# Masked expert attention followed by a four-layer causal transformer encoder

A Trainium2 kernel in raw Bass, and a series of changes to it. Each change is traced through the code, then its result is given.

The kernel runs an eight-head expert attention over 16 batch units and then a four-layer, sixteen-head causal encoder, with the units taking turns in two slots s. Every engine walks the step order that `plan.steps(n)` yields, and counting semaphores order the engines against each other. ScalarE writes the queries and keys to y, the DVE and Pool split them into hi and lo, and DMAs store the copies in the DRAM buffer split and stack them into kst and qbd. The PE then computes scores in mxp, from which the DVE takes negated row maxima, computes scores again for ScalarE's exponentials in probs, and multiplies these with the values in vst. The expert's result is kept in rest and added to the encoder's output at the end.

## The inputs

The reference program's inputs, by name, type and shape:

~~~text
L0_attn_x: float32 [16, 256, 128]
L0_attn_in_proj_w: float32 [4, 384, 128]
L0_attn_in_proj_b: float32 [4, 384]
L0_attn_out_proj_w: float32 [4, 128, 128]
L0_attn_out_proj_b: float32 [4, 128]
L0_attn_ffn1_w: float32 [4, 512, 128]
L0_attn_ffn1_b: float32 [4, 512]
L0_attn_ffn2_w: float32 [4, 128, 512]
L0_attn_ffn2_b: float32 [4, 128]
L0_attn_ln1_w: float32 [4, 128]
L0_attn_ln1_b: float32 [4, 128]
L0_attn_ln2_w: float32 [4, 128]
L0_attn_ln2_b: float32 [4, 128]
L0_attn_final_w: float32 [128]
L0_attn_final_b: float32 [128]
L0_ffn_router_prob: float32 [4, 256, 4]
L0_ffn_norm_w: float32 [128]
L0_ffn_norm_b: float32 [128]
L0_ffn_q_w: float32 [128, 128]
L0_ffn_q_b: float32 [128]
L0_ffn_k_w: float32 [128, 128]
L0_ffn_k_b: float32 [128]
L0_ffn_v_w: float32 [128, 128]
L0_ffn_v_b: float32 [128]
L0_ffn_o_w: float32 [128, 128]
L0_ffn_o_b: float32 [128]
~~~

## The kernel

This version passes the check below. Parts that the changes do not touch are left out, as marked.

~~~python
from contextlib import ExitStack
import numpy as np
import concourse.bass as bass
from concourse import mybir
F32 = mybir.dt.float32
F32R = mybir.dt.float32r
BF16 = mybir.dt.bfloat16
ALU = mybir.AluOpType
ACT = mybir.ActivationFunctionType
AX = mybir.AxisListType
P = 128
BATCH, T, D = 16, 256, 128
NT = T // P
LAYERS, FF = 4, 512
NF = FF // P
EPS = 1e-5
GROUPS = 4
CH = D // GROUPS
COPIES = 3
PARTS = ((0, 0, 1), (0, 1, 0))
ALIBI_ROW = 96
MAX_ROW = 127
MASKED = -1e30
QUARTER = BATCH // 4
OT_BANK = 2
A_Q, A_K, A_V, A_BV, A_BQ, A_BK, A_LNW, A_LNB, A_COLS = 0, 128, 256, 384, 512, 513, 514, 515, 516
C_O, C_BO, C_W1, C_W2, C_B2, C_LNW, C_LNB, C_B1, C_COLS = 0, 128, 256, 768, 1280, 1408, 1409, 1410, 1414
CF_COLS = 256
class Plan:
    def __init__(self, name, heads, causal, feed_forward, rounds):
        self.name, self.heads, self.causal, self.feed_forward, self.rounds = name, heads, causal, feed_forward, rounds
        self.dh = D // heads
        self.hg = heads // GROUPS
        self.scale = float(np.float32((self.dh if causal else D) ** -0.5))
        self.max_chunks = NT * self.hg // 2
        self.exp_chunks = 3 if causal else 2
        self.slot = 16 if causal else 32
        self.stack_dmas = self.hg + 1
        self.units = 2 * rounds
    def slot_steps(self, s, last_layer):
        def at(names, unit):
            return [(name, unit) for name in names.split()]
# ... lines 43 to 70 left out
        return out + (at("store", s - 2) if last_layer else [])
    def steps(self, n, last_layer=False):
        for step, off, *g in self.slot_steps(0, last_layer) + self.slot_steps(1, last_layer):
            u = 2 * n + off
            if not isinstance(n, int) or 0 <= u < self.units:
                yield step, u, off % 2, n + off // 2, g, off
EXPERT = Plan("F", 8, False, False, BATCH // 2)
FIRST_END = (LAYERS - 1) * BATCH // 2 + 1
ENCODER = Plan("L", 16, True, True, LAYERS * BATCH // 2)
class Semaphores:
    def __init__(self, sem, name):
# ... lines 82 to 120 left out
        self.c_gelu = sem(f"{name}_c_gelu")
        self.c_f2 = sem(f"{name}_c_f2")
        self.c_xb2 = sem(f"{name}_c_xb2")
        self.c_done = sem(f"{name}_c_done")
        self.wa = sem(f"{name}_wa")
        self.wc = sem(f"{name}_wc")
        self.wa_ok = sem(f"{name}_wa_ok")
        self.wc_ok = sem(f"{name}_wc_ok")
        self.parts = [sem(f"{name}_parts{s}") for s in range(2)]
        self.stk = [sem(f"{name}_stk{s}") for s in range(2)]
        self.nmax = [sem(f"{name}_nmax{s}") for s in range(2)]
def wait_past(eng, sem, value):
    if isinstance(value, int) and value <= 0:
        return
    eng.wait_ge(sem, value)
def settle(eng, passed):
    eng.sem_inc(passed, 1)
def rounds_of(eng, plan, body):
    body(-1)
    body(0)
    body(1)
    with eng.Fori(2, plan.rounds - 1) as n:
        body(n)
    body(plan.rounds - 1)
    body(plan.rounds)
def encoder_rounds(eng, body):
    body(-1)
    body(0)
    body(1)
    with eng.Fori(2, FIRST_END) as n:
        body(n)
    with eng.Fori(FIRST_END, ENCODER.rounds - 1) as n:
        body(n, last_layer=True)
    body(ENCODER.rounds - 1, last_layer=True)
    body(ENCODER.rounds, last_layer=True)
def build(nc, x_in, wa_l, wc_l, wa_f, wc_f, fin_w, rows_q, rows_k, rows_kf, seg_in, seg_out, out):
    with ExitStack() as ctx:
        def sb(name, shape, dt=F32):
            return ctx.enter_context(nc.sbuf_tensor(name, shape, dt))
        def ps(name, shape):
            return ctx.enter_context(nc.psum_tensor(name, shape, F32))
        def sem(name):
            return ctx.enter_context(nc.semaphore(name))
# ... lines 164 to 187 left out
        lo = sb("lo", [P, 2, 2 * T], F32R)
        negm = sb("negm", [P, 2, NT, 16])
        negt = sb("negt", [16, 2, NT, P], F32R)
        ost = sb("ost", [P, 2, 2, T])
        rec = sb("rec", [P, 2, 32])
        attn = sb("attn", [P, 2, NT, D])
        attnt = sb("attnt", [P, 2, T])
        xb = sb("xb", [P, 2, NT, D])
        xb2 = sb("xb2", [P, 2, NT, D])
        tmp = sb("tmp", [P, 2, NT, D])
        hid = sb("hid", [P, 2, NF, T])
        fo = sb("fo", [P, 2, NT, D])
        ident = sb("ident", [P, P])
        identb = sb("identb", [P, P], BF16)
        maskf = sb("maskf", [P, 2, P])
        maskb = sb("maskb", [P, 2, P], BF16)
        masktf = sb("masktf", [P, 4, P])
        masktb = sb("masktb", [P, 4, P], BF16)
        split = {p.name: nc.dram_tensor(f"split_{p.name}", [2, 2, p.hg, COPIES, p.dh, GROUPS * T], F32,
                                        kind="Internal").ap() for p in (EXPERT, ENCODER)}
        dense = [ps("dense0", [P, 512]), ps("dense1", [P, 512])]
        mxp = ps("mxp", [P, 3, 512])
        exp_ps = ps("exp_ps", [P, 2, 512])
        pvp = ps("pvp", [P, 512])
        s_x = [sem(f"s_x{k}") for k in range(4)]
        s_w = sem("s_w")
        s_init = sem("s_init")
        s_zero = sem("s_zero")
        s_initv = sem("s_initv")
# ... lines 217 to 233 left out
        S = {p.name: Semaphores(sem, p.name) for p in (EXPERT, ENCODER)}
# ... lines 235 to 239 left out
        def _(sp):
            xv = x_in.rearrange("b (t p) d -> p b t d", p=P)
            for k in range(4):
                sp.dma_start(rest[:, 4 * k:4 * k + 4, :, :], xv[:, 4 * k:4 * k + 4, :, :]).then_inc(s_x[k], 16)
            for dst, src in ((wa["F"], wa_f), (wc["F"], wc_f), (fin, fin_w), (seg_rows, seg_in), (seg_cols, seg_out)):
                sp.dma_start(dst[:], src).then_inc(s_w, 16)
            for dst, src in zip(constant, (rows_kf, rows_k, rows_q)):
                sp.dma_start(dst, src).then_inc(s_rows, 16)
            def keep_parts(plan, q, u, r, s):
                wait_past(sp, q.stk[s], 16 * plan.stack_dmas * r)
                settle(sp, passed_sp)
                for part, ready, source in ((0, q.a_hi, hi), (1, q.a_lo, lo)):
                    sp.wait_ge(ready, u + 1)
                    for qk in range(2):
                        for copy in range(COPIES):
                            if PARTS[qk][copy] == part:
                                dst = split[plan.name][s, qk, :, copy].rearrange("i d (g t) -> i (d g) t", t=T)
                                sp.dma_start(dst, source[:, s, qk * T:(qk + 1) * T].bitcast(F32)).then_inc(q.parts[s], 16)
            def stack_queries_and_keys(plan, q, u, r, s):
                sc = split[plan.name][s]
                sp.wait_ge(q.parts[s], 16 * 2 * COPIES * (r + 1))
                settle(sp, passed_sp)
                wait_past(sp, q.b_s, plan.exp_chunks * GROUPS * (u - 1))
                settle(sp, passed_sp)
                rows = COPIES * plan.dh
                sp.dma_start(kst[plan.name][0:plan.hg * rows, s, :, :].bitcast(F32),
                             sc[1].rearrange("i c d (g t) -> (i c d) g t", t=T)).then_inc(q.stk[s], 16)
                qd = qbd[plan.name][:, s].bitcast(F32).rearrange("p (g i) t -> p g i t", g=GROUPS)
                for i in range(plan.hg):
                    sp.dma_start(qd[i * rows:(i + 1) * rows, :, i, :],
                                 sc[0, i].rearrange("c d (g t) -> (c d) g t", t=T)).then_inc(q.stk[s], 16)
            def share(plan, q, step, u, s, r):
                if step == "qk+":
                    keep_parts(plan, q, u, r, s)
                elif step == "stack+":
                    stack_queries_and_keys(plan, q, u, r, s)
                elif step == "negt+":
                    sp.wait_ge(q.b_negt, u + 1)
                    sp.dma_start(qbd[plan.name][MAX_ROW:MAX_ROW + 1, s, :, :].bitcast(F32),
                                 negt[0:plan.heads, s, :, :].bitcast(F32)).then_inc(q.nmax[s], 16)
            def expert_round(n):
                for step, u, s, r, *_ in EXPERT.steps(n):
                    share(EXPERT, S["F"], step, u, s, r)
# ... lines 283 to 287 left out
            def load_a(layer):
                sp.wait_ge(q.a_vst, BATCH * layer)
                settle(sp, passed_sp)
                sp.dma_start(wa["L"][:], wa_l[layer]).then_inc(q.wa, 16)
                sp.wait_ge(q.wa, 16 * (layer + 1))
                settle(sp, passed_sp)
            def load_c(layer):
                sp.wait_ge(q.c_done, BATCH * (layer + 1))
                settle(sp, passed_sp)
                sp.dma_start(wc["L"][:], wc_l[layer]).then_inc(q.wc, 16)
                sp.wait_ge(q.wc, 16 * (layer + 1))
                settle(sp, passed_sp)
            ov = out.rearrange("b (t p) d -> b p t d", p=P)
            def encoder_round(n, first_of=None, last_of=None, last_layer=False):
                for step, u, s, r, *_ in ENCODER.steps(n, last_layer):
                    share(ENCODER, q, step, u, s, r)
# ... lines 304 to 312 left out
                    if step == "op":
                        if first_of is not None and s == 0:
                            load_c(first_of)
                        sp.sem_inc(q.wc_ok, 1)
            def layer_rounds(layer, last=False):
                with sp.Fori(1, per - 1) as j:
                    encoder_round(per * layer + j, last_layer=last)
                encoder_round(per * layer + per - 1, last_of=None if last else layer, last_layer=last)
# ... lines 321 to 328 left out
                layer_rounds(layer)
            encoder_round(per * (LAYERS - 1), first_of=LAYERS - 1)
            layer_rounds(LAYERS - 1, last=True)
            encoder_round(per * LAYERS, last_layer=True)
            for s in range(2):
                sp.wait_ge(s_store[s], 16 * (BATCH // 2 + 1))
        @block.gpsimd
        def _(pool):
            pool.memset(ident[:], 0.0).then_inc(s_init, 1)
            pool.memset(maskf[:], 0.0).then_inc(s_init, 1)
            pool.memset(half[:], -0.5).then_inc(s_init, 1)
            pool.memset(masktf[:], 0.0).then_inc(s_init, 1)
            pool.wait_ge(s_init, 4)
            pool.affine_select(out=ident[:], in_=ident[:], compare_op=ALU.not_equal, fill=1.0, base=0,
                               pattern=[[-1, P]], channel_multiplier=1).then_inc(s_init, 1)
            pool.affine_select(out=maskf[:], in_=maskf[:], compare_op=ALU.is_ge, fill=MASKED, base=0,
                               pattern=[[0, 2], [-1, P]], channel_multiplier=1).then_inc(s_init, 1)
            pool.affine_select(out=masktf[:], in_=masktf[:], compare_op=ALU.is_ge, fill=MASKED, base=0,
                               pattern=[[0, 4], [1, P]], channel_multiplier=-1).then_inc(s_init, 1)
            pool.wait_ge(s_init, 7)
            pool.tensor_copy(identb[:], ident[:]).then_inc(s_init, 1)
            pool.tensor_copy(maskb[:], maskf[:]).then_inc(s_init, 1)
            pool.tensor_copy(masktb[:], masktf[:]).then_inc(s_init, 1)
            def inverse_deviation_of_quarter(k, count):
                rows_ = slice(k * QUARTER * NT, (k + 1) * QUARTER * NT)
                pool.wait_ge(s_mv, count)
                pool.tensor_scalar(veps_all[:, rows_], mv_all[:, rows_, 1], EPS, None, ALU.add).then_inc(s_eps, 1)
                pool.wait_ge(s_eps, count)
                pool.tensor_tensor(rstd_all[:, rows_], veps_all[:, rows_], half[:, rows_], ALU.pow).then_inc(s_rstd, 1)
            def inverse_deviation(q, stage, u, s):
                k = "AC".index(stage)
                ready, eps, done = (q.a_mv, q.a_eps, q.a_rstd) if stage == "A" else (q.c_mv, q.c_eps, q.c_rstd)
                pool.wait_ge(ready, u + 1)
                settle(pool, passed_pool)
                pool.tensor_scalar(veps[:, k, s, :], mv[:, k, s, :, 1], EPS, None, ALU.add).then_inc(eps, 1)
                pool.wait_ge(eps, u + 1)
                pool.tensor_tensor(rstd[:, k, s, :], veps[:, k, s, :], half[:, 0:NT], ALU.pow).then_inc(done, 1)
            def steps(plan, n, last_layer=False):
                q = S[plan.name]
                for step, u, s, r, g, _ in plan.steps(n, last_layer):
                    if step == "ln":
                        inverse_deviation(q, "A", u, s)
                    elif step == "end":
                        b = u - (LAYERS - 1) * BATCH
                        pool.wait_ge(s_end_mv, b + 1)
                        settle(pool, passed_pool)
                        pool.tensor_scalar(veps[:, 2, s, :], mv[:, 2, s, :, 1], EPS, None, ALU.add).then_inc(s_end_eps, 1)
                        pool.wait_ge(s_end_eps, b + 1)
                        settle(pool, passed_pool)
                        pool.tensor_tensor(rstd[:, 2, s, :], veps[:, 2, s, :], half[:, 0:NT], ALU.pow)\
                            .then_inc(s_end_rstd, 1)
                        bias = fin[:, 1, :].unsqueeze(1).to_broadcast([P, NT, D])
                        pool.tensor_tensor(rest[:, b, :, :], rest[:, b, :, :], bias, ALU.add).then_inc(s_end_rest, 1)
                    elif step == "end+":
                        b = u - (LAYERS - 1) * BATCH
                        weight = fin[:, 0, :].unsqueeze(1).to_broadcast([P, NT, D])
                        pool.wait_ge(s_end_norm, b + 1)
                        settle(pool, passed_pool)
                        pool.tensor_tensor(tmp[:, s, :, :], tmp[:, s, :, :], weight, ALU.mult).then_inc(s_end_scaled, 1)
                        pool.wait_ge(s_end_scaled, b + 1)
                        pool.wait_ge(s_end_rest, b + 1)
                        pool.wait_ge(s_store[s], 16 * (b // 2 + 1))
                        settle(pool, passed_pool)
                        pool.tensor_tensor(fo[:, s, :, :], tmp[:, s, :, :], rest[:, b, :, :], ALU.add).then_inc(s_final, 1)
                    elif step == "qk+":
                        pool.wait_ge(q.a_hi, u + 1)
                        wait_past(pool, q.parts[s], 16 * 2 * COPIES * r)
                        pool.tensor_tensor(lo[:, s, :], y[:, s, :], hi[:, s, :].bitcast(F32), ALU.subtract)\
                            .then_inc(q.a_lo, 1)
                    elif step == "op":
                        if plan.causal:
                            bt = u % BATCH
                            pool.wait_ge(q.c_done, u + 1)
                            pool.wait_ge(q.wc_ok, u + 1)
                            wait_past(pool, q.c_add, u - 1)
                            settle(pool, passed_pool)
                            for t in range(NT):
                                last = pool.tensor_tensor(xb[:, s, t, :], state[:, bt, t, :], wc["L"][:, C_BO:C_BO + D], ALU.add)
                            last.then_inc(q.c_xb, 1)
                        else:
                            pool.wait_ge(s_norm, u + 1)
                            wait_past(pool, q.c_done, u - 1)
                            settle(pool, passed_pool)
                            pool.tensor_tensor(xb[:, s, :, :], state[:, u, :, :], rest[:, u, :, :], ALU.add)\
                                .then_inc(q.c_xb, 1)
                    elif step == "op+" and plan.feed_forward:
                        inverse_deviation(q, "C", u, s)
                        wait_past(pool, q.c_done, BATCH + u - 1)
                        settle(pool, passed_pool)
                        for t in range(NT):
                            last = pool.tensor_tensor(xb2[:, s, t, :], state[:, u % BATCH, t, :], wc["L"][:, C_B2:C_B2 + D], ALU.add)
                        last.then_inc(q.c_xb2, 1)
# ... lines 421 to 423 left out
            pool.wait_ge(s_zero, 3)
            pool.memset(vst["F"][:, :, :, :, :, 16:17], 1.0).then_inc(s_init, 1)
            pool.memset(vst["L"][:, :, :, 0, :, 8:9], 1.0).then_inc(s_init, 1)
            pool.memset(vst["L"][:, :, :, 1, :, 24:25], 1.0).then_inc(s_init, 1)
            for k in range(4):
                inverse_deviation_of_quarter(k, k + 1)
            pool.wait_ge(s_w, 16 * 5)
            rounds_of(pool, EXPERT, lambda n: steps(EXPERT, n))
            pool.wait_ge(S["F"].c_done, BATCH)
            pool.sem_inc(s_final, 2)
            for s in range(2):
                pool.sem_inc(s_store[s], 16)
            encoder_rounds(pool, lambda n, last_layer=False: steps(ENCODER, n, last_layer))
        @block.vector
        def _(dve):
            dve.memset(qbd["L"][0:ALIBI_ROW, :, :, :].bitcast(F32), 0.0).then_inc(s_initv, 1)
            def statistics_of_quarter(source, k, count):
                rows_ = range(k * QUARTER * NT, (k + 1) * QUARTER * NT)
                for r in rows_:
                    last = dve.bn_stats(stats_all[:, r, :], source[:, r // NT, r % NT, :])
                last.then_inc(s_stats, 1)
                dve.wait_ge(s_stats, count)
                settle(dve, passed_dve)
                for r in rows_:
                    last = dve.bn_aggr(mv_all[:, r, :], stats_all[:, r, :])
                last.then_inc(s_mv, 1)
            def first_norm(k):
                dve.wait_ge(s_rstd, k + 1)
                for b in range(k * QUARTER, (k + 1) * QUARTER):
                    for t in range(NT):
                        r = b * NT + t
                        last = dve.tensor_scalar(state[:, b, t, :], rest[:, b, t, :], mv_all[:, r, 0:1],
                                                 rstd_all[:, r:r + 1], ALU.subtract, ALU.mult)
                    last.then_inc(s_norm, 1)
# ... lines 458 to 464 left out
            dve.wait_ge(s_w, 16 * 5)
            def statistics(q, stage, u, s, source):
                k = "AC".index(stage)
                done, ready = (q.a_stats, q.a_mv) if stage == "A" else (q.c_stats, q.c_mv)
                settle(dve, passed_dve)
                for t in range(NT):
                    last = dve.bn_stats(stats[:, k, s, t, :], source[:, t, :])
                last.then_inc(done, 1)
                dve.wait_ge(done, u + 1)
                settle(dve, passed_dve)
                for t in range(NT):
                    last = dve.bn_aggr(mv[:, k, s, t, :], stats[:, k, s, t, :])
                last.then_inc(ready, 1)
            def normalise(q, stage, u, s, source):
                k = "AC".index(stage)
                rstd_ready, used, done = (q.a_rstd, q.a_xt, q.a_xn) if stage == "A" else (q.c_rstd, q.c_xt2, q.c_xn2)
                dve.wait_ge(rstd_ready, u + 1)
                wait_past(dve, used, u - 1)
                for t in range(NT):
                    last = dve.tensor_scalar(xn[:, k, s, t, :], source[:, t, :], mv[:, k, s, t, 0:1],
                                             rstd[:, k, s, t:t + 1], ALU.subtract, ALU.mult)
                last.then_inc(done, 1)
            def high_parts(q, u, r, s):
                dve.wait_ge(q.a_y, 2 * (u + 1))
                wait_past(dve, q.parts[s], 16 * 2 * COPIES * r)
                dve.tensor_copy(hi[:, s, :], y[:, s, :]).then_inc(q.a_hi, 1)
            def place_values(plan, q, u, s):
                dve.wait_ge(q.a_v, u + 1)
                wait_past(dve, q.b_pv, GROUPS * (u - 1))
                bias = wa[plan.name][:, A_BV:A_BV + D]
                halves = 2 if plan.causal else 1
                for h in range(halves):
                    width = D // halves
                    for t in range(NT):
                        i0 = dense[0][:, t * D + h * width:t * D + (h + 1) * width].rearrange("p (h d) -> p h d", d=plan.dh)
                        i1 = bias[:, h * width:(h + 1) * width].rearrange("p (h d) -> p h d", d=plan.dh)
                        o = vst[plan.name][:, s, t, h, :, plan.slot * h:plan.slot * h + plan.dh]
                        last = dve.tensor_tensor(o, i0, i1, ALU.add)
                last.then_inc(q.a_vst, 1)
            def maxima(plan, q, u, s, g, ch):
                c = plan.max_chunks * (GROUPS * u + g) + ch
                qt, pair = ch % NT, ch // NT
                dve.wait_ge(q.b_max, c + 1)
                if g == 0 and ch == 0:
                    wait_past(dve, q.b_nt, u - 1)
                keys = P if plan.causal and qt == 0 else T
                h0 = plan.hg * g + 2 * pair
                dve.tensor_reduce(negm[:, s, qt, h0:h0 + 2],
                                  mxp[:, (plan.max_chunks * g + ch) % 3, :].rearrange("p (h t) -> p h t", h=2)[:, :, 0:keys],
                                  AX.X, ALU.max, negate=True).then_inc(q.b_red, 1)
            def divide_by_sums(plan, q, u, s):
                slots = P // plan.slot * 4
                v = mxp[:, OT_BANK, :].rearrange("p (a c) -> p a c", c=plan.slot)
                dve.wait_ge(q.c_ot, u + 1)
                dve.reciprocal(rec[:, s, 0:slots], v[:, :, plan.dh]).then_inc(q.c_rec, 1)
                dve.wait_ge(q.c_rec, u + 1)
                wait_past(dve, q.c_at, u - 1)
                r = rec[:, s, 0:slots].unsqueeze(2).to_broadcast([P, slots, plan.dh])
                o = attn[:, s, :, :].rearrange("p t (a d) -> p (t a) d", d=plan.dh)
                dve.tensor_tensor(o, v[:, :, 0:plan.dh], r, ALU.mult).then_inc(q.c_attn, 1)
            def steps(plan, n, last_layer=False):
                q = S[plan.name]
                for step, u, s, r, g, _ in plan.steps(n, last_layer):
# ... lines 528 to 551 left out
                    elif step == "pv+":
                        dve.wait_ge(q.b_pv, GROUPS * (u + 1))
                        wait_past(dve, q.c_ot, u - 1)
                        dve.tensor_copy(ost[:, s, :, :].rearrange("p r t -> p (r t)"), pvp[:, :]).then_inc(q.c_ost, 1)
# ... lines 556 to 561 left out
                    elif step == "op+":
                        projected = dense[0][:, 0:T].rearrange("p (t d) -> p t d", t=NT)
                        dve.wait_ge(q.c_op, u + 1)
                        if plan.feed_forward:
                            dve.wait_ge(q.c_xb, u + 1)
                            dve.tensor_tensor(state[:, bt, :, :], projected, xb[:, s, :, :], ALU.add).then_inc(q.c_add, 1)
                            dve.wait_ge(q.c_add, u + 1)
                            statistics(q, "C", u, s, state[:, bt])
                        else:
                            bias = wc["F"][:, C_BO:C_BO + D].unsqueeze(1).to_broadcast([P, NT, D])
                            dve.tensor_tensor(tmp[:, s, :, :], projected, bias, ALU.add).then_inc(q.c_add, 1)
                            dve.wait_ge(q.c_add, u + 1)
                            dve.tensor_tensor(tmp[:, s, :, :], tmp[:, s, :, :], seg_cols[:], ALU.mult).then_inc(q.c_add2, 1)
                            dve.wait_ge(q.c_add2, u + 1)
                            dve.wait_ge(q.c_xb, u + 1)
                            dve.tensor_tensor(rest[:, bt, :, :], tmp[:, s, :, :], xb[:, s, :, :], ALU.add).then_inc(q.c_done, 1)
                    elif step == "end":
                        b = u - (LAYERS - 1) * BATCH
# ... lines 580 to 599 left out
                    elif step == "f2+":
                        dve.wait_ge(q.c_f2, u + 1)
                        dve.wait_ge(q.c_xb2, u + 1)
                        dve.tensor_tensor(state[:, bt, :, :], dense[0][:, 0:T].rearrange("p (t d) -> p t d", t=NT),
                                          xb2[:, s, :, :], ALU.add).then_inc(q.c_done, 1)
            rounds_of(dve, EXPERT, lambda n: steps(EXPERT, n))
            dve.wait_ge(S["F"].c_done, BATCH)
# ... lines 607 to 609 left out
        def _(act):
            act.wait_ge(s_rows, 16 * 3)
            for s in range(2):
                for stack, source in zip((kst["F"], kst["L"], qbd["L"]), constant):
                    act.activation(stack[ALIBI_ROW:P, s, :, :].rearrange("p h t -> p (h t)"), source, ACT.Copy)                       .then_inc(s_rounded, 1)
            act.wait_ge(s_w, 16 * 5)
            def steps(plan, n):
                q = S[plan.name]
                for step, u, s, r, g, _ in plan.steps(n):
                    if step == "xt+":
                        w = wa[plan.name]
                        act.wait_ge(q.a_xt, u + 1)
                        wait_past(act, q.a_v, u - 1)
                        act.activation(xnt[:, 0, s, :], dense[1][:, 0:T], ACT.Identity, bias=w[:, A_LNB:A_LNB + 1],
                                       scale=w[:, A_LNW:A_LNW + 1]).then_inc(q.a_xnt, 1)
                    elif step == "qk+":
                        w = wa[plan.name]
                        act.wait_ge(q.a_qk, u + 1)
                        wait_past(act, q.a_lo, u - 1)
                        for k, col in enumerate((A_BQ, A_BK)):
                            act.activation(y[:, s, k * T:(k + 1) * T], dense[1][:, k * T:(k + 1) * T], ACT.Identity,
                                           bias=w[:, col:col + 1]).then_inc(q.a_y, 1)
                    elif step == "exp":
                        G, ch = GROUPS * u + g[0], g[1]
                        if ch == 0:
                            wait_past(act, q.b_pv, G - GROUPS + 1)
                        act.wait_ge(q.b_s, plan.exp_chunks * G + ch + 1)
                        act.activation(probs[:, g[0], ch, :], exp_ps[:, (plan.exp_chunks * g[0] + ch) % 2, :], ACT.Exp,
                                       scale=plan.scale).then_inc(q.b_exp, 1)
                    elif step == "at+" and plan.causal:
                        act.wait_ge(q.c_at, u + 1)
                        wait_past(act, q.c_op, u - 1)
                        act.activation(attnt[:, s, :], dense[1][:, 0:T], ACT.Copy).then_inc(q.c_attnt, 1)
                    elif step == "xt2+":
                        w = wc["L"]
                        act.wait_ge(q.c_xt2, u + 1)
                        wait_past(act, q.c_f1, 2 * (u - 1))
                        act.activation(xnt[:, 1, s, :], dense[0][:, 0:T], ACT.Identity, bias=w[:, C_LNB:C_LNB + 1],
                                       scale=w[:, C_LNW:C_LNW + 1]).then_inc(q.c_xn2t, 1)
                    elif step == "f1+":
                        wait_past(act, q.c_f2, u - 1)
                        for f in range(NF):
                            if f % 2 == 0:
                                act.wait_ge(q.c_f1, 2 * u + f // 2 + 1)
                            act.activation(hid[:, s, f, :], dense[f // 2][:, (f % 2) * T:(f % 2 + 1) * T], ACT.Gelu,
                                           bias=wc["L"][:, C_B1 + f:C_B1 + f + 1]).then_inc(q.c_gelu, 1)
            rounds_of(act, EXPERT, lambda n: steps(EXPERT, n))
            act.wait_ge(S["F"].c_done, BATCH)
            rounds_of(act, ENCODER, lambda n: steps(ENCODER, n))
        @block.tensor
        def _(pe):
            def transposes(out_bank, sources, done):
                for k, src in enumerate(sources):
                    width = src.shape[0]
                    last = pe.transpose(out_bank[0:src.shape[1], k * width:(k + 1) * width], src, ident[:, :])
                last.then_inc(done, 1)
            def steps(plan, n, read):
                q = S[plan.name]
                def dense_job(bank, sem, count, unit_offset):
                    if read[bank] is not None:
                        before, per_round, constant = read[bank]
                        pe.wait_ge(before, per_round * n + constant)
                    read[bank] = (sem, 2 * count, count * (unit_offset + 1))
                for step, u, s, r, g, off in plan.steps(n):
# ... lines 674 to 679 left out
                    elif step == "qk":
                        w = wa[plan.name]
                        pe.wait_ge(q.a_xnt if plan.causal else q.a_mask, u + 1)
                        dense_job(1, q.a_y, 2, off)
                        for k, col in enumerate((A_Q, A_K)):
# ... lines 685 to 694 left out
                    elif step == "max":
                        ch = g[1]
                        if g == [0, 0]:
                            pe.wait_ge(q.stk[s], 16 * plan.stack_dmas * (r + 1))
                        k_unit = plan.max_chunks * g[0] + ch
                        bank = k_unit % 3
                        if k_unit >= 3:
                            pe.wait_ge(q.b_red, plan.max_chunks * GROUPS * u + k_unit - 2)
                        if k_unit == OT_BANK:
                            wait_past(pe, q.c_attn, u - 1)
                        qt, pair = ch % NT, ch // NT
                        for k in range(2):
                            h = plan.hg * g[0] + 2 * pair + k
                            last = pe.matmul(mxp[:, bank, k * T:(k + 1) * T],
                                             qbd[plan.name][0:MAX_ROW, s, h, qt * P:(qt + 1) * P],
                                             kst[plan.name][0:MAX_ROW, s, g[0], :],
                                             start=(k == 0), stop=True, skip_group_check=True)
                        if plan.causal:
                            o = mxp[:, bank, :].rearrange("p (h t) -> p h t", h=2)[:, :, qt * P:(qt + 1) * P]
                            last = pe.matmul(o, identb[:, :], maskb[:, :, :], start=False, stop=True,
                                             skip_group_check=True)
                        last.then_inc(q.b_max, 1)
                    elif step == "negt":
                        pe.wait_ge(q.b_red, GROUPS * plan.max_chunks * (u + 1))
                        dense_job(1, q.b_negt, 1, off)
                        transposes(dense[1], [negm[:, s, t, 0:plan.heads] for t in range(NT)], q.b_nt)
                    elif step == "exp":
                        ch, h0 = g[1], plan.hg * g[0]
                        if g == [0, 0]:
                            pe.wait_ge(q.nmax[s], 16 * (r + 1))
                        bank = (plan.exp_chunks * g[0] + ch) % 2
                        wait_past(pe, q.b_exp, plan.exp_chunks * (GROUPS * u + g[0]) + ch - 1)
                        if not plan.causal:
                            kt, rhs = ch, qbd["F"][:, s, h0:h0 + 2, :]
                        elif ch < 2:
# ... lines 730 to 740 left out
                    elif step == "pv":
                        G = GROUPS * u + g[0]
# ... lines 743 to 747 left out
                        for kt in range(NT):
                            for i in range(plan.hg):
                                if plan.causal:
                                    col, lead = i, half_ == 0 and kt == 0
                                    q0 = P * kt
                                    src = (probs[:, g[0], i // 2, (i % 2) * T:(i % 2 + 1) * T] if kt == 0 else
                                           probs[:, g[0], 2, i * P:(i + 1) * P])
                                    v = vst["L"][:, s, kt, half_, 4 * region + i, :]
                                    fin_ = half_ == 1 and kt == NT - 1
                                else:
                                    col, lead, q0 = 2 * half_ + i, kt == 0, 0
                                    src = probs[:, g[0], kt, i * T:(i + 1) * T]
                                    v = vst["F"][:, s, kt, 0, 4 * region + col, :]
                                    fin_ = kt == NT - 1
                                last = pe.matmul(pvp[32 * col:32 * col + 32, region * T + q0:(region + 1) * T], v, src,
                                                 start=lead, stop=fin_, skip_group_check=True,
                                                 tile_position=(0, 32 * col))
                        last.then_inc(q.b_pv, 1)
                    elif step == "ot":
                        pe.wait_ge(q.c_ost, u + 1)
                        transposes(mxp[:, OT_BANK, :], [ost[:, s, r, t * P:(t + 1) * P] for t in range(NT) for r in range(2)], q.c_ot)
                    elif step == "at":
                        pe.wait_ge(q.c_attn, u + 1)
# ... lines 771 to 803 left out
            def run(plan):
                read = [None, None]
                def body(n):
                    steps(plan, n, read)
                    for k in range(2):
                        if read[k] is not None:
                            before, per_round, constant = read[k]
                            read[k] = (before, per_round, constant - per_round)
                rounds_of(pe, plan, body)
            pe.wait_ge(s_init, 13)
            pe.wait_ge(s_initv, 1)
            pe.wait_ge(s_rounded, 6)
            pe.wait_ge(s_w, 16 * 5)
            run(EXPERT)
            pe.wait_ge(S["F"].c_done, BATCH)
            run(ENCODER)
def constant_rows():
    slopes = (2.0 ** -(2.0 ** -(np.log2(ENCODER.heads) - 3))) ** np.arange(1, ENCODER.heads + 1)
    slopes = slopes.astype(np.float32)
    bias = (slopes[:, None] * np.arange(T, dtype=np.float32)[None] / np.float32(ENCODER.scale)).astype(np.float32)
    high = (bias.view(np.uint32) & np.uint32(0xFFFFF000)).view(np.float32)
    low = bias - high
    n = P - ALIBI_ROW
    rq = np.zeros((n, GROUPS, ENCODER.hg, T), np.float32)
    rk = np.zeros((n, GROUPS, T), np.float32)
    for i in range(ENCODER.hg):
# ... lines 830 to 836 left out
def segments():
    experts = 4
    keep = np.arange(D)[:, None] < (D // 2 ** (np.arange(T) // (T // experts)))[None]
    keep = keep.astype(np.float32)
    return keep, np.ascontiguousarray(keep.T.reshape(NT, P, D).transpose(1, 0, 2))
def kernel(**inputs):
    import concourse.bacc as bacc
    from concourse.bass_utils import run_bass_kernel_spmd
    g = {k: np.asarray(v) for k, v in inputs.items()}
    def rows(v):
        return np.broadcast_to(v[None], (P, v.shape[0]))
    head = np.arange(D).reshape(2, 2, 4, ENCODER.dh)
    v_order = head.transpose(1, 0, 2, 3).reshape(-1)
    o_order = head.transpose(0, 2, 1, 3).reshape(-1)
    def by_stack(plan):
        return np.arange(D).reshape(GROUPS, plan.hg, plan.dh).transpose(1, 2, 0).reshape(-1)
    order, order_f = by_stack(ENCODER), by_stack(EXPERT)
    wa, wc = [], []
    for l in range(LAYERS):
        w, b = g["L0_attn_in_proj_w"][l], g["L0_attn_in_proj_b"][l]
        wa.append(np.concatenate([
            w[0:D][order].T, w[D:2 * D][order].T, w[2 * D:][v_order].T, rows(b[2 * D:][v_order]),
            b[0:D][order][:, None], b[D:2 * D][order][:, None], g["L0_attn_ln1_w"][l][:, None], g["L0_attn_ln1_b"][l][:, None]], 1))
        w2 = g["L0_attn_ffn2_w"][l].T.reshape(NF, P, D).transpose(1, 0, 2).reshape(P, -1)
        wc.append(np.concatenate([
            g["L0_attn_out_proj_w"][l].T[o_order], rows(g["L0_attn_out_proj_b"][l]), g["L0_attn_ffn1_w"][l].T, w2,
            rows(g["L0_attn_ffn2_b"][l]), g["L0_attn_ln2_w"][l][:, None], g["L0_attn_ln2_b"][l][:, None],
            g["L0_attn_ffn1_b"][l].reshape(NF, P).T], 1))
    wa_f = np.concatenate([
        g["L0_ffn_q_w"][order_f].T, g["L0_ffn_k_w"][order_f].T, g["L0_ffn_v_w"].T, rows(g["L0_ffn_v_b"]),
# ... lines 867 to 876 left out
    for name, a in named.items():
        a = np.ascontiguousarray(a)
        arrays[f"in_{name}"] = a
        args.append(nc.dram_tensor(f"in_{name}", a.shape, mybir.dt.from_np(a.dtype), kind="ExternalInput").ap())
    result = nc.dram_tensor("out_0", (BATCH, T, D), F32, kind="ExternalOutput").ap()
# ... lines 882 to 885 left out
~~~

## The check

Each version is built for the chip and then run in the instruction-level simulator with its race detector on. The run must end, and the outputs must be finite and agree with the reference within bounds. A version can fail by a data race (a PSUM bank conflict among them), a semaphore race, a deadlock, NaN or inf, wrong values, a read of memory that it has not written, or a refusal by the build. The simulator fills memory that was never written with NaN and refuses most reads of bytes that still belong to an earlier tile.

## Change 1, to the kernel above

~~~diff
--- before.py
+++ after.py
@@ -127,6 +127,7 @@
         self.wa_ok = sem(f"{name}_wa_ok")
         self.wc_ok = sem(f"{name}_wc_ok")
         self.parts = [sem(f"{name}_parts{s}") for s in range(2)]
+        self.lo_parts = [sem(f"{name}_lo_parts{s}") for s in range(2)]
         self.stk = [sem(f"{name}_stk{s}") for s in range(2)]
         self.nmax = [sem(f"{name}_nmax{s}") for s in range(2)]
 def wait_past(eng, sem, value):
@@ -248,16 +249,17 @@
             def keep_parts(plan, q, u, r, s):
                 wait_past(sp, q.stk[s], 16 * plan.stack_dmas * r)
                 settle(sp, passed_sp)
-                for part, ready, source in ((0, q.a_hi, hi), (1, q.a_lo, lo)):
-                    sp.wait_ge(ready, u + 1)
-                    for qk in range(2):
-                        for copy in range(COPIES):
-                            if PARTS[qk][copy] == part:
-                                dst = split[plan.name][s, qk, :, copy].rearrange("i d (g t) -> i (d g) t", t=T)
-                                sp.dma_start(dst, source[:, s, qk * T:(qk + 1) * T].bitcast(F32)).then_inc(q.parts[s], 16)
+                sp.wait_ge(q.a_hi, u + 1)
+                for qk in range(2):
+                    for copy in range(COPIES):
+                        if PARTS[qk][copy] == 0:
+                            dst = split[plan.name][s, qk, :, copy].rearrange("i d (g t) -> (d g) i t", t=T)
+                            sp.dma_start(dst, hi[:, s, qk * T:(qk + 1) * T].bitcast(F32)).then_inc(q.parts[s], 16)
             def stack_queries_and_keys(plan, q, u, r, s):
                 sc = split[plan.name][s]
-                sp.wait_ge(q.parts[s], 16 * 2 * COPIES * (r + 1))
+                sp.wait_ge(q.parts[s], 16 * 4 * (r + 1))
+                settle(sp, passed_sp)
+                sp.wait_ge(q.lo_parts[s], 16 * 2 * (r + 1))
                 settle(sp, passed_sp)
                 wait_past(sp, q.b_s, plan.exp_chunks * GROUPS * (u - 1))
                 settle(sp, passed_sp)
@@ -392,9 +394,15 @@
                         pool.tensor_tensor(fo[:, s, :, :], tmp[:, s, :, :], rest[:, b, :, :], ALU.add).then_inc(s_final, 1)
                     elif step == "qk+":
                         pool.wait_ge(q.a_hi, u + 1)
-                        wait_past(pool, q.parts[s], 16 * 2 * COPIES * r)
+                        wait_past(pool, q.lo_parts[s], 16 * 2 * r)
                         pool.tensor_tensor(lo[:, s, :], y[:, s, :], hi[:, s, :].bitcast(F32), ALU.subtract)\
                             .then_inc(q.a_lo, 1)
+                        wait_past(pool, q.stk[s], 16 * plan.stack_dmas * r)
+                        pool.wait_ge(q.a_lo, u + 1)
+                        settle(pool, passed_pool)
+                        for qk in range(2):
+                            dst = split[plan.name][s, qk, :, PARTS[qk].index(1)].rearrange("i d (g t) -> (d g) i t", t=T)
+                            pool.dma_start(dst, lo[:, s, qk * T:(qk + 1) * T].bitcast(F32)).then_inc(q.lo_parts[s], 16)
                     elif step == "op":
                         if plan.causal:
                             bt = u % BATCH
@@ -486,7 +494,7 @@
                 last.then_inc(done, 1)
             def high_parts(q, u, r, s):
                 dve.wait_ge(q.a_y, 2 * (u + 1))
-                wait_past(dve, q.parts[s], 16 * 2 * COPIES * r)
+                wait_past(dve, q.parts[s], 16 * 4 * r)
                 dve.tensor_copy(hi[:, s, :], y[:, s, :]).then_inc(q.a_hi, 1)
             def place_values(plan, q, u, s):
                 dve.wait_ge(q.a_v, u + 1)
~~~

The change moves the DMAs of lo to the Pool queue with their own semaphore lo_parts, and writes both parts into split through a "(d g) i t" view. Two things are to be checked: whether that view matches the row order by_stack gives hi and lo, and whether the waits on a_lo, stk and lo_parts order Pool's DMAs against every other use of lo and split.

`by_stack` reshapes the 128 features to `(GROUPS, plan.hg, plan.dh)` and transposes by `(1, 2, 0)`, so partition (i * dh + d) * 4 + g of hi and lo holds row i, d, g. The view `(d g) i t` pairs partition (d * 4 + g) * hg + i with that row. In the expert, partition 1 holds feature 32 and is written to i = 1, d = 0, g = 0, the row of feature 16. Head 0's sixteen rows take partitions 8 * d, which hold features 0, 2, up to 30: half of them belong to head 1.

The waits are in order. SP's four DMAs add 64 to `parts` and Pool's two add 32 to `lo_parts`, the amounts awaited per round. Pool rewrites lo after 32 * r, and issues its DMAs after `a_lo` and `stk`.

`stack_queries_and_keys` still reads split by i, d and g. Queries and keys are shuffled alike, but each head's score now sums features of other heads, while the values keep their own order. The attention weights come out finite and wrong in both plans.

Verdict: it gives wrong values.

Result: the version gave wrong values.

~~~text
output 0 (16, 256, 128): relative error 1.202e+00 (under 2e-2 is asked for); farthest at (5, 63, 12): -165.4944610595703 for 32.71648406982422
~~~

## Change 2, to the kernel above

This one passes the check and is taken as given; a later change starts from it.

~~~diff
--- before.py
+++ after.py
@@ -486,7 +486,7 @@
                 last.then_inc(done, 1)
             def high_parts(q, u, r, s):
                 dve.wait_ge(q.a_y, 2 * (u + 1))
-                wait_past(dve, q.parts[s], 16 * 2 * COPIES * r)
+                wait_past(dve, q.parts[s], 16 * 4 * r)
                 dve.tensor_copy(hi[:, s, :], y[:, s, :]).then_inc(q.a_hi, 1)
             def place_values(plan, q, u, s):
                 dve.wait_ge(q.a_v, u + 1)
~~~

## Change 3, on top of change 2

~~~diff
--- before.py
+++ after.py
@@ -127,6 +127,7 @@
         self.wa_ok = sem(f"{name}_wa_ok")
         self.wc_ok = sem(f"{name}_wc_ok")
         self.parts = [sem(f"{name}_parts{s}") for s in range(2)]
+        self.lo_parts = [sem(f"{name}_lo_parts{s}") for s in range(2)]
         self.stk = [sem(f"{name}_stk{s}") for s in range(2)]
         self.nmax = [sem(f"{name}_nmax{s}") for s in range(2)]
 def wait_past(eng, sem, value):
@@ -248,16 +249,17 @@
             def keep_parts(plan, q, u, r, s):
                 wait_past(sp, q.stk[s], 16 * plan.stack_dmas * r)
                 settle(sp, passed_sp)
-                for part, ready, source in ((0, q.a_hi, hi), (1, q.a_lo, lo)):
-                    sp.wait_ge(ready, u + 1)
-                    for qk in range(2):
-                        for copy in range(COPIES):
-                            if PARTS[qk][copy] == part:
-                                dst = split[plan.name][s, qk, :, copy].rearrange("i d (g t) -> i (d g) t", t=T)
-                                sp.dma_start(dst, source[:, s, qk * T:(qk + 1) * T].bitcast(F32)).then_inc(q.parts[s], 16)
+                sp.wait_ge(q.a_hi, u + 1)
+                for qk in range(2):
+                    for copy in range(COPIES):
+                        if PARTS[qk][copy] == 0:
+                            dst = split[plan.name][s, qk, :, copy].rearrange("i d (g t) -> i (d g) t", t=T)
+                            sp.dma_start(dst, hi[:, s, qk * T:(qk + 1) * T].bitcast(F32)).then_inc(q.parts[s], 16)
             def stack_queries_and_keys(plan, q, u, r, s):
                 sc = split[plan.name][s]
-                sp.wait_ge(q.parts[s], 16 * 2 * COPIES * (r + 1))
+                sp.wait_ge(q.parts[s], 16 * 4 * (r + 1))
+                settle(sp, passed_sp)
+                sp.wait_ge(q.lo_parts[s], 16 * 2 * (r + 1))
                 settle(sp, passed_sp)
                 wait_past(sp, q.b_s, plan.exp_chunks * GROUPS * (u - 1))
                 settle(sp, passed_sp)
@@ -392,9 +394,15 @@
                         pool.tensor_tensor(fo[:, s, :, :], tmp[:, s, :, :], rest[:, b, :, :], ALU.add).then_inc(s_final, 1)
                     elif step == "qk+":
                         pool.wait_ge(q.a_hi, u + 1)
-                        wait_past(pool, q.parts[s], 16 * 2 * COPIES * r)
+                        wait_past(pool, q.lo_parts[s], 16 * 2 * r)
                         pool.tensor_tensor(lo[:, s, :], y[:, s, :], hi[:, s, :].bitcast(F32), ALU.subtract)\
                             .then_inc(q.a_lo, 1)
+                        wait_past(pool, q.stk[s], 16 * plan.stack_dmas * r)
+                        pool.wait_ge(q.a_lo, u + 1)
+                        settle(pool, passed_pool)
+                        for qk in range(2):
+                            dst = split[plan.name][s, qk, :, PARTS[qk].index(1)].rearrange("i d (g t) -> i (d g) t", t=T)
+                            pool.dma_start(dst, lo[:, s, qk * T:(qk + 1) * T].bitcast(F32)).then_inc(q.lo_parts[s], 16)
                     elif step == "op":
                         if plan.causal:
                             bt = u % BATCH
~~~

The change issues the DMAs of lo from the Pool queue with their own semaphore lo_parts, leaving parts to count the four DMAs of hi. Two things are to be checked: whether stack_queries_and_keys starts only after all six copies in split have landed, and whether Pool's waits on stk, a_lo and lo_parts protect lo and split without closing a cycle of waits.

PARTS gives four copies of hi and two of lo per unit. SP's DMAs add 64 to `q.parts[s]`, Pool's add 32 to `q.lo_parts[s]`, and `stack_queries_and_keys` waits for `16 * 4 * (r + 1)` and `16 * 2 * (r + 1)`. Both queues start the slot's next copies behind `q.stk[s]`, so no later increment can fill these totals. By the Trainium skill's DMA page the full count means landed data: all six copies are in split.

`wait_past(pool, q.lo_parts[s], 16 * 2 * r)` precedes the subtraction that rewrites lo, `pool.wait_ge(q.a_lo, u + 1)` the DMAs that read it, and `stk` at 48 * r or 80 * r their writes to split. `high_parts` awaits `16 * 4 * r`, exactly the earlier hi DMAs.

The awaited stack DMAs are those of unit u - 2. SP issues them before `keep_parts` of u, which awaits the same count on the same queue. They need Pool's lo DMAs of u - 2, already issued ahead on Pool's queue, and `b_s` of unit u - 4. Each new wait points back in the common step order, so no circle closes.

Verdict: it passes the check.

Result: the version passed the check.

## Change 4, on top of change 3

~~~diff
--- before.py
+++ after.py
@@ -200,8 +200,8 @@
         fo = sb("fo", [P, 2, NT, D])
         ident = sb("ident", [P, P])
         identb = sb("identb", [P, P], BF16)
-        maskf = sb("maskf", [P, 2, P])
-        maskb = sb("maskb", [P, 2, P], BF16)
+        band = sb("band", [P, T])
+        masked = sb("masked", [P, T])
         masktf = sb("masktf", [P, 4, P])
         masktb = sb("masktb", [P, 4, P], BF16)
         split = {p.name: nc.dram_tensor(f"split_{p.name}", [2, 2, p.hg, COPIES, p.dh, GROUPS * T], F32,
@@ -337,19 +337,18 @@
         @block.gpsimd
         def _(pool):
             pool.memset(ident[:], 0.0).then_inc(s_init, 1)
-            pool.memset(maskf[:], 0.0).then_inc(s_init, 1)
+            pool.memset(band[:], 0.0).then_inc(s_init, 1)
             pool.memset(half[:], -0.5).then_inc(s_init, 1)
             pool.memset(masktf[:], 0.0).then_inc(s_init, 1)
             pool.wait_ge(s_init, 4)
             pool.affine_select(out=ident[:], in_=ident[:], compare_op=ALU.not_equal, fill=1.0, base=0,
                                pattern=[[-1, P]], channel_multiplier=1).then_inc(s_init, 1)
-            pool.affine_select(out=maskf[:], in_=maskf[:], compare_op=ALU.is_ge, fill=MASKED, base=0,
-                               pattern=[[0, 2], [-1, P]], channel_multiplier=1).then_inc(s_init, 1)
+            pool.affine_select(out=band[:, P:T], in_=band[:, P:T], compare_op=ALU.is_ge, fill=MASKED, base=0,
+                               pattern=[[-1, P]], channel_multiplier=1).then_inc(s_init, 1)
             pool.affine_select(out=masktf[:], in_=masktf[:], compare_op=ALU.is_ge, fill=MASKED, base=0,
                                pattern=[[0, 4], [1, P]], channel_multiplier=-1).then_inc(s_init, 1)
             pool.wait_ge(s_init, 7)
             pool.tensor_copy(identb[:], ident[:]).then_inc(s_init, 1)
-            pool.tensor_copy(maskb[:], maskf[:]).then_inc(s_init, 1)
             pool.tensor_copy(masktb[:], masktf[:]).then_inc(s_init, 1)
             def inverse_deviation_of_quarter(k, count):
                 rows_ = slice(k * QUARTER * NT, (k + 1) * QUARTER * NT)
@@ -444,6 +443,7 @@
             encoder_rounds(pool, lambda n, last_layer=False: steps(ENCODER, n, last_layer))
         @block.vector
         def _(dve):
+            dve.wait_ge(s_init, 7)
             dve.memset(qbd["L"][0:ALIBI_ROW, :, :, :].bitcast(F32), 0.0).then_inc(s_initv, 1)
             def statistics_of_quarter(source, k, count):
                 rows_ = range(k * QUARTER * NT, (k + 1) * QUARTER * NT)
@@ -517,6 +517,14 @@
                     wait_past(dve, q.b_nt, u - 1)
                 keys = P if plan.causal and qt == 0 else T
                 h0 = plan.hg * g + 2 * pair
+                if plan.causal:
+                    settle(dve, passed_dve)
+                    scores = mxp[:, (plan.max_chunks * g + ch) % 3, :].rearrange("p (h t) -> p h t", h=2)
+                    for h in range(2):
+                        last = dve.tensor_tensor_reduce(masked[:, 0:keys], scores[:, h, 0:keys], band[:, T - keys:T], -1.0,
+                                                        -MASKED, ALU.add, ALU.min, negm[:, s, qt, h0 + h:h0 + h + 1])
+                    last.then_inc(q.b_red, 1)
+                    return
                 dve.tensor_reduce(negm[:, s, qt, h0:h0 + 2],
                                   mxp[:, (plan.max_chunks * g + ch) % 3, :].rearrange("p (h t) -> p h t", h=2)[:, :, 0:keys],
                                   AX.X, ALU.max, negate=True).then_inc(q.b_red, 1)
@@ -717,10 +725,6 @@
                                              qbd[plan.name][0:MAX_ROW, s, h, qt * P:(qt + 1) * P],
                                              kst[plan.name][0:MAX_ROW, s, g[0], :],
                                              start=(k == 0), stop=True, skip_group_check=True)
-                        if plan.causal:
-                            o = mxp[:, bank, :].rearrange("p (h t) -> p h t", h=2)[:, :, qt * P:(qt + 1) * P]
-                            last = pe.matmul(o, identb[:, :], maskb[:, :, :], start=False, stop=True,
-                                             skip_group_check=True)
                         last.then_inc(q.b_max, 1)
                     elif step == "negt":
                         pe.wait_ge(q.b_red, GROUPS * plan.max_chunks * (u + 1))
@@ -818,7 +822,7 @@
                             before, per_round, constant = read[k]
                             read[k] = (before, per_round, constant - per_round)
                 rounds_of(pe, plan, body)
-            pe.wait_ge(s_init, 13)
+            pe.wait_ge(s_init, 12)
             pe.wait_ge(s_initv, 1)
             pe.wait_ge(s_rounded, 6)
             pe.wait_ge(s_w, 16 * 5)
~~~

The change replaces the causal mask matmul with a tensor_tensor_reduce that adds band to the scores, writes masked and reduces into negm. Two things are to be checked: whether successive writes of masked by the DVE are ordered against each other, and whether the band slice, the scale of -1.0 and the minimum from -MASKED give the negated causal maximum for both query tiles.

In the causal branch `for h in range(2)` issues two `tensor_tensor_reduce` instructions, and both have `masked[:, 0:keys]` as output. In the first chunk, g = 0 and ch = 0, keys is 128, so both write columns 0 to 127. The h = 0 instruction carries no increment, since `last.then_inc(q.b_red, 1)` is attached to h = 1 alone. `settle` is a bare `sem_inc` ahead of the loop, and the wait on `q.b_max` stands ahead of both writes. When h = 1 writes, nothing has reported the h = 0 write of the same bytes. Consecutive chunks share the fault, but this pair is met first.

`band` is zero apart from MASKED at t > p in columns 128 to 255. The query tiles read `band[:, 128:256]` and `band[:, 0:256]`, and the minimum of negated sums from 1e30 is the negated causal maximum.

A chip would not be harmed: masked is never read, and each reduction fills its own column of negm. The check nevertheless counts two unordered writes of masked as a data race.

Verdict: it fails with a data race.

Result: the version failed with a data race.

~~~text
RaceCondition: Single-core race (core 0)
WRITE(masked) without proper synchronization with prior op WRITE(masked) which is DVE instruction #528, but this WRITE is only synchronized with DVE instructions through #525.
Prior Instruction I-2363 : DVE TENSOR_TENSOR_REDUCE_ADD_MIN out=[dt.float32@masked_set:[[256, 128], [1, 128]], dt.float32@negm_set:[[64, 128], [1, 1]]] in=[dt.float32@mxp_set:[[1536, 128], [1, 128]], dt.float32@band_set+128:[[256, 128], [1, 128]], 1000000000000000000000000000000, -1] isa_opcode=174 verify=True op_name=TENSOR_TENSOR_REDUCE_ADD_MIN rd1_en=True subdim=0 shape=CustomDveShape.TTSS imm2=0.0 row=1 perf_max=0 stateful=False 
[cut]
~~~

## Change 5, on top of change 3

~~~diff
--- before.py
+++ after.py
@@ -253,7 +253,7 @@
                 for qk in range(2):
                     for copy in range(COPIES):
                         if PARTS[qk][copy] == 0:
-                            dst = split[plan.name][s, qk, :, copy].rearrange("i d (g t) -> i (d g) t", t=T)
+                            dst = split[plan.name][s, qk, :, copy].rearrange("i d (g t) -> (d g) i t", t=T)
                             sp.dma_start(dst, hi[:, s, qk * T:(qk + 1) * T].bitcast(F32)).then_inc(q.parts[s], 16)
             def stack_queries_and_keys(plan, q, u, r, s):
                 sc = split[plan.name][s]
@@ -401,7 +401,7 @@
                         pool.wait_ge(q.a_lo, u + 1)
                         settle(pool, passed_pool)
                         for qk in range(2):
-                            dst = split[plan.name][s, qk, :, PARTS[qk].index(1)].rearrange("i d (g t) -> i (d g) t", t=T)
+                            dst = split[plan.name][s, qk, :, PARTS[qk].index(1)].rearrange("i d (g t) -> (d g) i t", t=T)
                             pool.dma_start(dst, lo[:, s, qk * T:(qk + 1) * T].bitcast(F32)).then_inc(q.lo_parts[s], 16)
                     elif step == "op":
                         if plan.causal:
@@ -857,7 +857,7 @@
     v_order = head.transpose(1, 0, 2, 3).reshape(-1)
     o_order = head.transpose(0, 2, 1, 3).reshape(-1)
     def by_stack(plan):
-        return np.arange(D).reshape(GROUPS, plan.hg, plan.dh).transpose(1, 2, 0).reshape(-1)
+        return np.arange(D).reshape(GROUPS, plan.hg, plan.dh).transpose(2, 0, 1).reshape(-1)
     order, order_f = by_stack(ENCODER), by_stack(EXPERT)
     wa, wc = [], []
     for l in range(LAYERS):
~~~

The change writes hi and lo into split through a "(d g) i t" view and reorders the query and key columns in by_stack. Two things are to be checked: whether by_stack's new order is the order in which that view walks the partitions, and whether everything downstream of split and order, for both plans, still finds each head's rows where it expects them.

The new `by_stack` turns `(GROUPS, plan.hg, plan.dh)` into (dh, GROUPS, hg), so partition (d * 4 + g) * hg + i holds feature g * 32 + i * dh + d. The view `(d g) i t` walks d, then g, then i, and pairs the same partition number with row i, d, g. Expert partition 3 gives d = 0, g = 1, i = 1, feature 48, on both sides. Encoder partition 5 gives d = 0, g = 1, i = 1, feature 40, on both sides. The SBUF side stays a plain 128-partition slice; the reordering lies in DRAM.

Downstream, split keeps its layout of i, copy, d and (g t), and each row holds the feature it held in the version it starts from. `stack_queries_and_keys` reads `(i c d) g t` and `(c d) g t` as earlier, so kst and qbd receive the same rows. The encoder permutes query and key weights and biases by one `order`, the expert's weights use `order_f` from the same function, and the encoder's values use `v_order`. The DMA counts, four for hi and two for lo, and their waits are untouched.

Verdict: it passes the check.

Result: the version passed the check.

## Change 6, to the kernel above

~~~diff
--- before.py
+++ after.py
@@ -756,7 +756,7 @@
                                     fin_ = half_ == 1 and kt == NT - 1
                                 else:
                                     col, lead, q0 = 2 * half_ + i, kt == 0, 0
-                                    src = probs[:, g[0], kt, i * T:(i + 1) * T]
+                                    src = probs[:, g[0], i, kt * T:(kt + 1) * T]
                                     v = vst["F"][:, s, kt, 0, 4 * region + col, :]
                                     fin_ = kt == NT - 1
                                 last = pe.matmul(pvp[32 * col:32 * col + 32, region * T + q0:(region + 1) * T], v, src,
@@ -812,7 +812,7 @@
                 rounds_of(pe, plan, body)
             pe.wait_ge(s_init, 13)
             pe.wait_ge(s_initv, 1)
-            pe.wait_ge(s_rounded, 6)
+            pe.wait_ge(s_rounded, 4)
             pe.wait_ge(s_w, 16 * 5)
             run(EXPERT)
             pe.wait_ge(S["F"].c_done, BATCH)
~~~

The change swaps the head and key-tile indices with which the expert's pv step reads probs, and lowers the PE's wait on s_rounded to four. Two things are to be checked: whether probs[:, g[0], i, kt * T:(kt + 1) * T] holds what exp wrote for head i and key tile kt, and whether every constant row of kst and qbd is ready before the PE reads it.

In the expert's exp step `kt, rhs = ch, qbd["F"][:, s, h0:h0 + 2, :]` makes chunk ch the key tile, with two heads of 256 queries as columns. ScalarE writes that chunk to `probs[:, g[0], ch, :]`, so head i of key tile kt lies at index kt, columns i * T to (i + 1) * T. The new `src` takes index i, columns kt * T onward. For i = kt the slices coincide. For i = 0, kt = 1 it reads key tile 0 of head 1, and for i = 1, kt = 0 key tile 1 of head 0, while `v` is still `vst["F"][:, s, kt, 0, 4 * region + col, :]`.

ScalarE issues six constant copies; the first four cover kst of the expert in both slots. The other two fill encoder rows of slot 1. They stand ahead of all expert activations on ScalarE's strict FIFO queue, and the PE enters the encoder only after `S["F"].c_done`, so those rows are ready.

Half of each expert head's products therefore pair the wrong probabilities with its values. The error enters rest, which is added to the output: finite, wrong values.

Verdict: it gives wrong values.

Result: the version gave wrong values.

~~~text
output 0 (16, 256, 128): relative error 8.371e-01 (under 2e-2 is asked for); farthest at (9, 34, 84): -53.84944152832031 for 86.91278839111328
~~~

## Change 7, on top of change 3

~~~diff
--- before.py
+++ after.py
@@ -200,8 +200,7 @@
         fo = sb("fo", [P, 2, NT, D])
         ident = sb("ident", [P, P])
         identb = sb("identb", [P, P], BF16)
-        maskf = sb("maskf", [P, 2, P])
-        maskb = sb("maskb", [P, 2, P], BF16)
+        band = sb("band", [P, T])
         masktf = sb("masktf", [P, 4, P])
         masktb = sb("masktb", [P, 4, P], BF16)
         split = {p.name: nc.dram_tensor(f"split_{p.name}", [2, 2, p.hg, COPIES, p.dh, GROUPS * T], F32,
@@ -337,19 +336,18 @@
         @block.gpsimd
         def _(pool):
             pool.memset(ident[:], 0.0).then_inc(s_init, 1)
-            pool.memset(maskf[:], 0.0).then_inc(s_init, 1)
+            pool.memset(band[:], 0.0).then_inc(s_init, 1)
             pool.memset(half[:], -0.5).then_inc(s_init, 1)
             pool.memset(masktf[:], 0.0).then_inc(s_init, 1)
             pool.wait_ge(s_init, 4)
             pool.affine_select(out=ident[:], in_=ident[:], compare_op=ALU.not_equal, fill=1.0, base=0,
                                pattern=[[-1, P]], channel_multiplier=1).then_inc(s_init, 1)
-            pool.affine_select(out=maskf[:], in_=maskf[:], compare_op=ALU.is_ge, fill=MASKED, base=0,
-                               pattern=[[0, 2], [-1, P]], channel_multiplier=1).then_inc(s_init, 1)
+            pool.affine_select(out=band[:, P:T], in_=band[:, P:T], compare_op=ALU.is_ge, fill=MASKED, base=0,
+                               pattern=[[-1, P]], channel_multiplier=1).then_inc(s_init, 1)
             pool.affine_select(out=masktf[:], in_=masktf[:], compare_op=ALU.is_ge, fill=MASKED, base=0,
                                pattern=[[0, 4], [1, P]], channel_multiplier=-1).then_inc(s_init, 1)
             pool.wait_ge(s_init, 7)
             pool.tensor_copy(identb[:], ident[:]).then_inc(s_init, 1)
-            pool.tensor_copy(maskb[:], maskf[:]).then_inc(s_init, 1)
             pool.tensor_copy(masktb[:], masktf[:]).then_inc(s_init, 1)
             def inverse_deviation_of_quarter(k, count):
                 rows_ = slice(k * QUARTER * NT, (k + 1) * QUARTER * NT)
@@ -444,6 +442,7 @@
             encoder_rounds(pool, lambda n, last_layer=False: steps(ENCODER, n, last_layer))
         @block.vector
         def _(dve):
+            dve.wait_ge(s_init, 7)
             dve.memset(qbd["L"][0:ALIBI_ROW, :, :, :].bitcast(F32), 0.0).then_inc(s_initv, 1)
             def statistics_of_quarter(source, k, count):
                 rows_ = range(k * QUARTER * NT, (k + 1) * QUARTER * NT)
@@ -517,6 +516,14 @@
                     wait_past(dve, q.b_nt, u - 1)
                 keys = P if plan.causal and qt == 0 else T
                 h0 = plan.hg * g + 2 * pair
+                if plan.causal:
+                    settle(dve, passed_dve)
+                    scores = mxp[:, (plan.max_chunks * g + ch) % 3, :].rearrange("p (h t) -> p h t", h=2)
+                    for h in range(2):
+                        last = dve.tensor_tensor_reduce(scores[:, h, 0:keys], scores[:, h, 0:keys], band[:, T - keys:T],
+                                                        -1.0, -MASKED, ALU.add, ALU.min, negm[:, s, qt, h0 + h:h0 + h + 1])
+                    last.then_inc(q.b_red, 1)
+                    return
                 dve.tensor_reduce(negm[:, s, qt, h0:h0 + 2],
                                   mxp[:, (plan.max_chunks * g + ch) % 3, :].rearrange("p (h t) -> p h t", h=2)[:, :, 0:keys],
                                   AX.X, ALU.max, negate=True).then_inc(q.b_red, 1)
@@ -717,10 +724,6 @@
                                              qbd[plan.name][0:MAX_ROW, s, h, qt * P:(qt + 1) * P],
                                              kst[plan.name][0:MAX_ROW, s, g[0], :],
                                              start=(k == 0), stop=True, skip_group_check=True)
-                        if plan.causal:
-                            o = mxp[:, bank, :].rearrange("p (h t) -> p h t", h=2)[:, :, qt * P:(qt + 1) * P]
-                            last = pe.matmul(o, identb[:, :], maskb[:, :, :], start=False, stop=True,
-                                             skip_group_check=True)
                         last.then_inc(q.b_max, 1)
                     elif step == "negt":
                         pe.wait_ge(q.b_red, GROUPS * plan.max_chunks * (u + 1))
@@ -818,7 +821,7 @@
                             before, per_round, constant = read[k]
                             read[k] = (before, per_round, constant - per_round)
                 rounds_of(pe, plan, body)
-            pe.wait_ge(s_init, 13)
+            pe.wait_ge(s_init, 12)
             pe.wait_ge(s_initv, 1)
             pe.wait_ge(s_rounded, 6)
             pe.wait_ge(s_w, 16 * 5)
~~~

The change drops the causal mask matmul and lets maxima add band to the scores in place in mxp while reducing into negm. Two things are to be checked: whether b_red and b_max order the DVE's writes to each mxp bank against the PE's use of it, and whether band, the scale and the minimum give the negated causal maximum for both query tiles.

The PE fills bank `(plan.max_chunks * g + ch) % 3` and raises `b_max`; the DVE enters after `dve.wait_ge(q.b_max, c + 1)`. Its two reductions work in separate 256-column halves, and `b_red` follows the second on a strict FIFO queue. Within a unit the PE reuses the bank three chunks later and awaits `b_red` at 16 * u + k_unit - 2, the count that chunk k_unit - 3 raises. Across units, the order that kept the PE off a bank the DVE was reading serves the writes too. By the Trainium skill's PSUM page VectorE writes leave the `has_written` bits alone. `start=(k == 0)` clears the bank's bits, so the second matmul overwrites what the DVE left.

`band` is zero except for MASKED at t > p in columns 128 to 255. For qt = 0, keys is 128 and the slice is the triangle; for qt = 1 it is 128 zeros and the triangle. With scale -1.0 a masked key becomes about 1e30 and a kept one its negated score. The minimum from 1e30 is the negated causal maximum, and `dve.wait_ge(s_init, 7)` lies ahead of every read of band.

Verdict: it passes the check.

Result: the version passed the check.

## Change 8, on top of change 3

~~~diff
--- before.py
+++ after.py
@@ -200,8 +200,8 @@
         fo = sb("fo", [P, 2, NT, D])
         ident = sb("ident", [P, P])
         identb = sb("identb", [P, P], BF16)
-        maskf = sb("maskf", [P, 2, P])
-        maskb = sb("maskb", [P, 2, P], BF16)
+        band = sb("band", [P, T])
+        masked = sb("masked", [P, T])
         masktf = sb("masktf", [P, 4, P])
         masktb = sb("masktb", [P, 4, P], BF16)
         split = {p.name: nc.dram_tensor(f"split_{p.name}", [2, 2, p.hg, COPIES, p.dh, GROUPS * T], F32,
@@ -337,19 +337,18 @@
         @block.gpsimd
         def _(pool):
             pool.memset(ident[:], 0.0).then_inc(s_init, 1)
-            pool.memset(maskf[:], 0.0).then_inc(s_init, 1)
+            pool.memset(band[:], 0.0).then_inc(s_init, 1)
             pool.memset(half[:], -0.5).then_inc(s_init, 1)
             pool.memset(masktf[:], 0.0).then_inc(s_init, 1)
             pool.wait_ge(s_init, 4)
             pool.affine_select(out=ident[:], in_=ident[:], compare_op=ALU.not_equal, fill=1.0, base=0,
                                pattern=[[-1, P]], channel_multiplier=1).then_inc(s_init, 1)
-            pool.affine_select(out=maskf[:], in_=maskf[:], compare_op=ALU.is_ge, fill=MASKED, base=0,
-                               pattern=[[0, 2], [-1, P]], channel_multiplier=1).then_inc(s_init, 1)
+            pool.affine_select(out=band[:, P:T], in_=band[:, P:T], compare_op=ALU.is_ge, fill=MASKED, base=0,
+                               pattern=[[-1, P]], channel_multiplier=1).then_inc(s_init, 1)
             pool.affine_select(out=masktf[:], in_=masktf[:], compare_op=ALU.is_ge, fill=MASKED, base=0,
                                pattern=[[0, 4], [1, P]], channel_multiplier=-1).then_inc(s_init, 1)
             pool.wait_ge(s_init, 7)
             pool.tensor_copy(identb[:], ident[:]).then_inc(s_init, 1)
-            pool.tensor_copy(maskb[:], maskf[:]).then_inc(s_init, 1)
             pool.tensor_copy(masktb[:], masktf[:]).then_inc(s_init, 1)
             def inverse_deviation_of_quarter(k, count):
                 rows_ = slice(k * QUARTER * NT, (k + 1) * QUARTER * NT)
@@ -444,6 +443,7 @@
             encoder_rounds(pool, lambda n, last_layer=False: steps(ENCODER, n, last_layer))
         @block.vector
         def _(dve):
+            dve.wait_ge(s_init, 7)
             dve.memset(qbd["L"][0:ALIBI_ROW, :, :, :].bitcast(F32), 0.0).then_inc(s_initv, 1)
             def statistics_of_quarter(source, k, count):
                 rows_ = range(k * QUARTER * NT, (k + 1) * QUARTER * NT)
@@ -517,6 +517,14 @@
                     wait_past(dve, q.b_nt, u - 1)
                 keys = P if plan.causal and qt == 0 else T
                 h0 = plan.hg * g + 2 * pair
+                if plan.causal:
+                    settle(dve, passed_dve)
+                    scores = mxp[:, (plan.max_chunks * g + ch) % 3, :].rearrange("p (h t) -> p h t", h=2)
+                    for h in range(2):
+                        last = dve.tensor_tensor_reduce(scores[:, h, 0:keys], scores[:, h, 0:keys], band[:, T - keys:T],
+                                                        -1.0, -MASKED, ALU.add, ALU.min, negm[:, s, qt, h0 + h:h0 + h + 1])
+                    last.then_inc(q.b_red, 1)
+                    return
                 dve.tensor_reduce(negm[:, s, qt, h0:h0 + 2],
                                   mxp[:, (plan.max_chunks * g + ch) % 3, :].rearrange("p (h t) -> p h t", h=2)[:, :, 0:keys],
                                   AX.X, ALU.max, negate=True).then_inc(q.b_red, 1)
@@ -717,10 +725,6 @@
                                              qbd[plan.name][0:MAX_ROW, s, h, qt * P:(qt + 1) * P],
                                              kst[plan.name][0:MAX_ROW, s, g[0], :],
                                              start=(k == 0), stop=True, skip_group_check=True)
-                        if plan.causal:
-                            o = mxp[:, bank, :].rearrange("p (h t) -> p h t", h=2)[:, :, qt * P:(qt + 1) * P]
-                            last = pe.matmul(o, identb[:, :], maskb[:, :, :], start=False, stop=True,
-                                             skip_group_check=True)
                         last.then_inc(q.b_max, 1)
                     elif step == "negt":
                         pe.wait_ge(q.b_red, GROUPS * plan.max_chunks * (u + 1))
@@ -818,7 +822,7 @@
                             before, per_round, constant = read[k]
                             read[k] = (before, per_round, constant - per_round)
                 rounds_of(pe, plan, body)
-            pe.wait_ge(s_init, 13)
+            pe.wait_ge(s_init, 12)
             pe.wait_ge(s_initv, 1)
             pe.wait_ge(s_rounded, 6)
             pe.wait_ge(s_w, 16 * 5)
~~~

The change replaces the causal mask matmul with a tensor_tensor_reduce that adds band in place in mxp and reduces into negm; masked is allocated but not used. Two things are to be checked: whether the DVE's writes to an mxp bank are ordered against the PE's matmuls there, and whether band is complete before maxima reads it and yields the negated causal maximum.

Chunk 0 of encoder unit u lies in bank 0. The DVE touches it after `b_max` reaches 16 * u + 1; its reductions write columns from 0 and from 256, which do not overlap, and the second raises `b_red`. Chunk 3 returns to bank 0, and the PE first awaits `b_red` at 16 * u + 1. The DVE's next write there awaits `b_max` at 16 * u + 4, so within a unit the writes to one bank are chained through the PE. Across units, the order that already kept the PE off a bank that the DVE was reading serves these writes as well. Leftover sums do no harm: the Trainium skill's PSUM page says VectorE writes do not set `has_written`, and `start=(k == 0)` clears the bank's bits, so both matmuls overwrite. No instruction touches masked.

Pool issues four memsets, waits for 4, issues three `affine_select` and waits for 7 before its copies. The DVE's opening `dve.wait_ge(s_init, 7)` therefore means that band is complete. The later total is 4 + 3 + 2 + 3 = 12, as the PE awaits.

`band[:, T - keys:T]` is the triangle for qt = 0, and 128 zeros followed by the triangle for qt = 1. Negated sums put masked keys near 1e30, so the minimum from 1e30 is the negated causal maximum.

Verdict: it passes the check.

Result: the version passed the check.
